# A change to a kernel

A Trainium2 kernel in raw Bass. Each change is traced through the code before it is run; then its result is given, and at the end why.

## The inputs

The reference program's inputs, by name, type and shape:

~~~text
L0_attn_x: float32 [1, 2048, 128]
L0_attn_Wq: float32 [16, 128]
L0_attn_bq: float32 [16]
L0_attn_Wk: float32 [16, 128]
L0_attn_bk: float32 [16]
L0_attn_Wv: float32 [128, 128]
L0_attn_bv: float32 [128]
L0_attn_gamma: float32 [1]
L0_ffn_gate_w: float32 [128, 64]
L0_ffn_gate_bias: float32 [64]
L0_ffn_all_gate_proj: float32 [64, 128, 96]
L0_ffn_all_up_proj: float32 [64, 128, 96]
L0_ffn_all_down_proj: float32 [64, 96, 128]
L0_ffn_sh_gate: float32 [128, 192]
L0_ffn_sh_up: float32 [128, 192]
L0_ffn_sh_down: float32 [192, 128]
L1_attn_W_off: float32 [128, 64]
L1_attn_b_off: float32 [64]
L1_attn_W_attn: float32 [128, 32]
L1_attn_b_attn: float32 [32]
L1_attn_W_out: float32 [128, 128]
L1_attn_b_out: float32 [128]
L1_ffn_gate_w: float32 [8, 128]
L1_ffn_gate_up_proj: float32 [8, 1024, 128]
L1_ffn_down_proj: float32 [8, 128, 512]
~~~

## The kernel

This version passes the check below. Parts that the changes do not touch are left out, as marked.

~~~python
import math
from contextlib import ExitStack
import concourse.bass as bass
import numpy as np
from concourse import mybir
P = 128
T = 2048
NT = T // P
BANK = 512
CH = 512
NC = T // CH
H = 8
# ... lines 13 to 16 left out
KSC = KROWS + 3
EPS = 1e-5
E0, TOP0, SCALE0 = 64, 6, 2.5
# ... lines 20 to 33 stand in the diff
        out[name] = (at, at + n)
        at += n
    return out, at
FC, NF = columns(F32_COLS)
BC, NB = columns(BF_COLS)
def constants():
# ... lines 40 to 56 left out
    ud = np.zeros((P, P))
# ... lines 58 to 70 left out
    selw, sela, selb = np.zeros((P, 2, P)), np.zeros((P, 2, P)), np.zeros((P, 4, P))
    for m in range(2):
        selw[64 + 16 * m + p // 8, m, p] = 1
        sela[32 + 16 * m + p // 8, m, p] = 1
# ... lines 75 to 87 stand in the diff
            return stack.enter_context(nc.sbuf_tensor(name, shape, dt))
        sems = {}
        def sem(name):
            if name not in sems:
                sems[name] = ctx.enter_context(nc.semaphore(name))
            return sems[name]
# ... lines 94 to 104 stand in the diff
        half = sb("half", [P, NT])
        wvt = sb("wvt", [P, P])
# ... lines 107 to 113 left out
        bol = sb("bol", [P, 2 * HP])
        wout = sb("wout", [P, P])
# ... lines 116 to 121 stand in the diff
            return CF[:, s + lo:(s + hi if hi else e)]
        def cb(name, lo=0, hi=None):
            s, e = BC[name]
            return CB[:, s + lo:(s + hi if hi else e)]
        def bank(b, n=1):
            return PS[:, b * BANK:(b + n) * BANK]
# ... lines 128 to 145 left out
        flow = ExitStack()
        PB = [sb(f"PB{i}", [P, HG, CH], f32, flow) for i in range(3)]
# ... lines 148 to 155 stand in the diff
        MK = sb("MK", [P, 2, SUB0, T], f32, moe_mem)
        SL = [sb(f"SL{i}", [P, CH], f32, moe_mem) for i in range(2)]
        SU = [sb(f"SU{i}", [P, CH], f32, moe_mem) for i in range(2)]
        HF = [sb(f"HF{i}", [P, CH], f32, moe_mem) for i in range(2)]
        top8 = sb("top8", [P, NT, 8], f32, moe_mem)
        rsum = sb("rsum", [P, NT], f32, moe_mem)
# ... lines 162 to 165 left out
        sc = sb("sc", [P, NT, E0], f32, moe_mem)
        bs = sb("bs", [P, NT, E0], f32, moe_mem)
# ... lines 168 to 173 stand in the diff
        ix = [sb(f"ix{i}", [P, NT, HP], f32, lk) for i in range(4)]
        iint = sb("iint", [P, NT, HP], mybir.dt.int32, lk)
# ... lines 176 to 181 left out
        PR = [sb(f"PR{i}", [P, T], f32, lk) for i in range(2)]
        dx = sb("dx", [P, 8], f32, lk)
# ... lines 184 to 190 stand in the diff
        N_PAIRS = len(ROUNDS) * PER_ROUND
        def pair_of(u):
# ... lines 193 to 195 left out
        def pair_banks(u):
            return bank(2 * (u % 3), 2)
        def units(slots):
# ... lines 199 to 205 stand in the diff
            m["n_body"] = len(m["body"])
            m["n_pro"] = len(m["pro"])
# ... lines 208 to 211 left out
        def _(sp):
            def load(dst, src, name="loaded"):
                sp.dma_start(dst, src).then_inc(sem(name), 16)
# ... lines 215 to 224 left out
            load(wol[:, :], a["wol"], "rest_loaded")
            load(bol[:, :], a["bol"].partition_broadcast(P), "rest_loaded")
# ... lines 227 to 244 stand in the diff
                sub, nb, npro, n = m["sub"], m["n_body"], m["n_pro"], m["halves"] // 2
                load_masks(l, 0, 0, mask_dram)
                load_masks(l, 0, 1, mask_dram)
                with sp.Fori(1, n) as it:
                    for h in range(2):
                        sp.wait_ge(sem(f"w_split{l}_{h}"), it * sub)
                        load_weights(l, it, h, weights)
                    for h in range(2):
                        sp.wait_ge(sem(f"h_ready{l}"), npro + (it - 1) * nb + (h + 1) * nb // 2)
                        load_masks(l, it, h, mask_dram)
                sp.sem_inc(sem(f"w_loaded{l}_0"), 16)
            sp.dma_start(WR[:, 2 * SUB0 - 2:2 * SUB0, :], a["wsh"]).then_inc(sem("wsh_loaded"), 16)
            load_weights(0, 0, 0, a["w0"])
            sp.wait_ge(sem("wsh_split"), 2)
            load_weights(0, 0, 1, a["w0"])
            sp.wait_ge(sem("mask_t0"), 4)
# ... lines 261 to 276 stand in the diff
        @block.tensor
        def _(pe):
            mm = nc.tensor.matmul
            ident = cf("ident")
            def transpose_norm(l):
# ... lines 282 to 288 stand in the diff
            pe.wait_ge(sem("xt_ready"), NC)
            pe.wait_ge(sem("qkv_loaded"), 64)
# ... lines 291 to 321 left out
            for tp in range(NT // 2):
                if tp >= 2:
                    pe.wait_ge(sem("bound_ready"), tp - 1)
                for tt in range(2):
                    for g in range(G):
                        for j in range(HG):
                            r = slice(32 * j, 32 * j + KROWS)
                            t = 2 * tp + tt
                            at = (4 * (tp % 2) + j) * BANK + (2 * g + tt) * P
# ... lines 331 to 339 left out
            def scores(u):
# ... lines 341 to 356 left out
            def values(u):
# ... lines 358 to 362 left out
                at = (6 + rnd % 2) * BANK
                for j in range(HG):
                    last = mm(PS[32 * j:32 * j + 32, at + q.start:at + q.stop], VS[:, n, g * HG + j, :],
                              PB[u // 2 % 3][:, 2 * (j % 2) + j // 2, q], start=(n == 0 and part == 0), stop=(n == NT - 1),
                              skip_group_check=True)
# ... lines 368 to 389 left out
            def masks_back(l, src, n):
                pe.wait_ge(sem(f"mask_ready{l}"), 1)
                for t in range(NT):
                    last = nc.tensor.transpose(PS[0:n, t * P:(t + 1) * P], src[:, t, 0:n], ident)
                last.then_inc(sem(f"mask_psum{l}"), 1)
            def moe(l):
                m = MOE[l]
                nb, npro = m["n_body"], m["n_pro"]
                gu, down_done, taken = sem(f"gu_done{l}"), sem(f"down_done{l}"), sem(f"su_done{l}")
# ... lines 399 to 409 left out
                def run(seq, base, due, it=None, first=False):
                    due = list(due)
                    for k, (slot, c) in enumerate(seq):
                        if it is not None and c == 0:
                            h, i = divmod(slot, m["sub"])
                            pe.wait_ge(sem(f"w_split{l}_{h}"), it * m["sub"] + i + 1)
                        if not (first and k < 2):
                            pe.wait_ge(taken, base + k - 1)
                        x = slice(c * CH, (c + 1) * CH)
                        for i in range(2):
                            o, w = bank(2 * (k % 2) + i), slice(i * P, (i + 1) * P)
                            mm(o, WL[:, slot, w], XH[:, x], start=True, stop=False)
                            mm(o, WH[:, slot, w], XL[:, x], start=False, stop=False)
                            last = mm(o, WH[:, slot, w], XH[:, x], start=False, stop=True)
                        last.then_inc(gu, 1)
                        due.append((slot, c))
                        if len(due) > 3:
# ... lines 427 to 441 stand in the diff
            def moe_back(l):
                for q in range(NC):
                    pe.wait_ge(sem("yt_ready"), NC * l + q + 1)
                    for t in range(4 * q, 4 * q + 4):
                        last = nc.tensor.transpose(PS[:, t * P:(t + 1) * P], YT[:, t * P:(t + 1) * P], ident)
                    last.then_inc(sem("y_psum"), 1)
# ... lines 448 to 469 left out
            for f, (kind, i) in enumerate(fills):
                base = 4 if f % 2 == 0 else 0
# ... lines 472 to 490 left out
            for t in range(NT):
                o = PS[:, 4 * BANK + t * P:4 * BANK + (t + 1) * P]
                mm(o, PR[0][:, t * P:(t + 1) * P], cw[:, :], start=True, stop=False)
                last = mm(o, PR[1][:, t * P:(t + 1) * P], cw[:, :], start=False, stop=True)
                if t % 4 == 3:
# ... lines 496 to 505 stand in the diff
            def norm_out(l):
                for q in range(NC):
                    act.wait_ge(sem("xt_psum"), NC * l + q + 1)
                    nc.scalar.copy(XT[:, q * CH:(q + 1) * CH], bank(q)).then_inc(sem("xt_ready"), 1)
            norm_out(0)
            for i in range(4):
                for step in range(2):
# ... lines 513 to 518 left out
                    nc.scalar.copy(TB[i % 3][:, :], F[i][:, :]).then_inc(sem("part_ready"), 1)
# ... lines 520 to 537 left out
            def weights_leading(slot, name):
                nc.scalar.copy(WH[:, slot, :], WR[:, slot, :]).then_inc(sem(name), 1)
# ... lines 540 to 549 left out
            def moe(l):
                m = MOE[l]
                nb, npro = m["n_body"], m["n_pro"]
                def leading(u, buf, first=False):
# ... lines 554 to 556 left out
                    nc.scalar.copy(HH[buf][:, :], HF[buf % 2][:, :]).then_inc(sem(f"hh_ready{l}"), 1)
                def run(seq, base, it=None, first=False):
                    for k in range(len(seq)):
                        act.wait_ge(sem(f"gu_done{l}"), base + k + 1)
                        if not (first and k < 2):
                            act.wait_ge(sem(f"su_done{l}"), base + k - 1)
                        A(SL[k % 2][:, :], bank(2 * (k % 2)), ACT.Silu).then_inc(sem(f"silu_done{l}"), 1)
                        if not (first and k < 1):
                            leading(base + k - 1, (k - 1) % 4, first and k < 5)
                        if it is not None:
                            for half, i, due in splits(m, k):
                                if i == 0:
                                    act.wait_ge(sem(f"w_loaded{l}_{half}"), (it + 2 - half) * 16)
# ... lines 570 to 583 stand in the diff
                for q in range(NC):
                    nc.scalar.copy(YT[:, q * CH:(q + 1) * CH], bank(4 + q)).then_inc(sem("yt_ready"), 1)
# ... lines 586 to 588 left out
            A(TS[:, :, 64:96], TS[:, :, 64:96], ACT.Exp).then_inc(sem("exps_ready"), 1)
            act.wait_ge(sem("ts_psum"), 1)
            nc.scalar.copy(TI[:, :], PS[0:64, 0:T]).then_inc(sem("ti_ready"), 1)
            nc.scalar.copy(TW[64:96, :], PS[64:96, 0:T]).then_inc(sem("ti_ready"), 1)
            for m, f in ((0, 3), (1, 8)):
                act.wait_ge(sem("expand_psum"), f)
# ... lines 595 to 607 stand in the diff
            def norm_scale(l):
                pool.wait_ge(sem("moments_ready"), l + 1)
                gp.tensor_scalar(rstd[:, :], moments[:, :, 1], EPS, None, ALU.add).then_inc(sem("var_ready"), 1)
# ... lines 611 to 616 stand in the diff
            pool.wait_ge(sem("pool_zero"), 2)
# ... lines 618 to 624 stand in the diff
                    sem(done_name), 1)
            def split_x(l):
                pool.wait_ge(sem("xt_ready"), NC * (2 * l + 2))
                gp.tensor_copy(XH[:, :], XT[:, :]).then_inc(sem("x_hi"), 1)
                pool.wait_ge(sem("x_hi"), l + 1)
                gp.tensor_tensor(XL[:, :], XT[:, :], XH[:, :].bitcast(f32), ALU.subtract).then_inc(sem("x_split"), 1)
            def split_first(l):
                for i in range(MOE[l]["sub"]):
                    weights_rest(i, f"w_hi{l}", i + 1, f"w_split{l}_0")
            def moe(l):
                m = MOE[l]
                nb, npro, sub = m["n_body"], m["n_pro"], m["sub"]
                def run(seq, base, it=None, first=False):
# ... lines 638 to 644 stand in the diff
                            pool.wait_ge(sem(f"hl_ready{l}"), base + k - 1)
# ... lines 646 to 665 stand in the diff
            split_x(0)
            split_first(0)
            moe(0)
            norm_scale(2)
# ... lines 670 to 679 stand in the diff
            TS_, TT, STT = v.tensor_scalar, v.tensor_tensor, v.scalar_tensor_tensor
            def after(ins, name, n):
                ins.then_inc(sem(name), 1)
                dve.wait_ge(sem(name), n)
            def norm(l):
# ... lines 685 to 687 left out
                for t in range(NT):
                    last = v.bn_aggr(moments[:, t, :], stats[:, t, :])
# ... lines 690 to 696 stand in the diff
            norm(0)
# ... lines 698 to 703 stand in the diff
                TS_(F[i][:, :], bank(4 * ((i + 1) % 2), 4), bqk[:, i:i + 1], 1.0 if i < 2 else 0.2 / math.sqrt(DQK),
                    ALU.add, ALU.mult).then_inc(sem("f_ready"), 1)
            dve.wait_ge(sem("v_psum"), 1)
            dve.wait_ge(sem("pool_zero"), 5)
            TT(VS[:, :, :, 0:DV], bank(4, 4).rearrange("p (t h d) -> p t h d", h=H, d=DV),
               bvb[:, :].rearrange("p (h d) -> p h d", d=DV).unsqueeze(1).to_broadcast([P, NT, H, DV]),
               ALU.add).then_inc(sem("v_ready"), 1)
            targets = [KS[0], KS[1], QS[0], QS[1]]
            def split(i):
                sel = cf("ksel") if i < 2 else cf("qsel")
                dve.wait_ge(sem("part_ready"), 2 * i + 1)
                STT(F[i][:, :], TB[i % 3][:, :], sel[:, 0:1], F[i][:, :], ALU.mult, ALU.add).then_inc(sem("rest1_ready"), 1)
# ... lines 716 to 761 left out
            dve.wait_ge(sem("xs_ready"), 1)
# ... lines 763 to 773 left out
            norm(1)
            def masks_out(l, n):
# ... lines 776 to 795 stand in the diff
            TS_(sc[:, :, :], sc[:, :, :], SCALE0, None, ALU.mult).then_inc(sem("mask_ready0"), 1)
            masks_out(0, E0)
            def moe(l):
                m = MOE[l]
                nb, npro = m["n_body"], m["n_pro"]
                def rest_of(u, buf, first=False):
# ... lines 802 to 804 left out
                    TT(HL[buf][:, :], HF[buf % 2][:, :], HH[buf][:, :].bitcast(f32), ALU.subtract).then_inc(sem(f"hl_ready{l}"), 1)
                def run(seq, base, first=False):
                    for k in range(len(seq)):
                        dve.wait_ge(sem(f"silu_done{l}"), base + k + 1)
                        if not (first and k < 2):
                            dve.wait_ge(sem(f"h_ready{l}"), base + k - 1)
# ... lines 811 to 824 stand in the diff
                    last = v.tensor_copy(X[:, 4 * q:4 * q + 4, :], bank(q).rearrange("p (t c) -> p t c", c=P))
                    last.then_inc(sem(f"x_moe{l}"), 1)
                dve.wait_ge(sem(f"x_moe{l}"), NC)
            moe(0)
            norm(2)
            dve.wait_ge(sem("xt_ready"), 2 * NC + 1)
            TS_(dx[:, :], cf("amask"), XT[:, 0:1], None, ALU.mult).then_inc(sem("dx_ready"), 1)
# ... lines 832 to 834 left out
            lg = OL[:, :, HP:2 * HP].rearrange("p t (h k) -> p t h k", k=PT)
# ... lines 836 to 871 left out
            for m in range(2):
# ... lines 873 to 879 left out
                STT(AW[:, :], bank(4 if f % 2 == 0 else 0, 4), cf("aval"), WE[:, :], ALU.is_equal, ALU.mult).then_inc(
# ... lines 881 to 884 left out
                TT(PR[m][:, :], bank(4 if f % 2 == 0 else 0, 4), AW[:, :], ALU.mult).then_inc(sem("expanded_dve"), 1)
            dve.wait_ge(sem("xs_ready"), 2)
            for q in range(NC):
                dve.wait_ge(sem("lookup_psum"), q + 1)
                last = TT(X[:, 4 * q:4 * q + 4, :], XS[:, 4 * q:4 * q + 4, :],
                          bank(4 + q).rearrange("p (t c) -> p t c", c=P), ALU.add)
            after(last, "x_lookup", 1)
# ... lines 892 to 909 stand in the diff
    d = {"x": f["L0_attn_x"].reshape(T, P), "consts": constants()}
    wqk, bqk = np.zeros((P, 4, P), np.float32), np.zeros((P, 4), np.float32)
# ... lines 912 to 923 left out
    def weights(gate, up, down, halves):
        parts = [gate.reshape(P, halves, -1, P), up.reshape(P, halves, -1, P),
                 down.reshape(halves, -1, P, P).transpose(2, 0, 1, 3)]
        return np.concatenate(parts, 3).transpose(1, 0, 2, 3)
# ... lines 928 to 932 left out
                       np.pad(f["L0_ffn_sh_down"], ((0, pad), (0, 0))), 1)[0]
    d["wol"] = np.concatenate([f["L1_attn_W_off"][:, 0::2], f["L1_attn_W_attn"]], 1)
# ... lines 935 to 943 stand in the diff
    from concourse.bass_utils import run_bass_kernel_spmd as run
    nc = bacc.Bacc("TRN2", target_bir_lowering=False, num_devices=1)
# ... lines 946 to 953 left out
~~~

## The check

Each version is built for the chip and then run in the instruction-level simulator with its race detector on. The run must end, and the outputs must be finite and agree with the reference within bounds. A version can fail by a data race, a semaphore race, a deadlock, NaN or inf, wrong values, a read of memory that it has not written, or a refusal by the build. The simulator fills memory that was never written with NaN and refuses most reads of bytes that still belong to an earlier tile.

## Change 1, to the kernel above

~~~diff
--- before.py
+++ after.py
@@ -20,14 +20,16 @@
 E1, TOP1 = 8, 2
 HP, PT = 32, 4
 SUB0 = 3
-SUB1 = 4
 HALVES0 = E0 * 96 // P // SUB0
-HALVES1 = E1
+I1 = 512
+XW = P + 1 + 2 * E1
+TILES1 = (T * TOP1 + E1 * (P - 1)) // P
+NXG = 8
 SEGMENTS0 = [(s, p0, p1, e) for s in range(SUB0) for e in range(4)
              for p0, p1 in [(max(96 * e - 128 * s, 0), min(96 * (e + 1) - 128 * s, 128))] if p0 < p1]
 F32_COLS = [("ident", P), ("ksel", 2), ("qsel", 2), ("bval", 1), ("aval", 1), ("pmask", 2), ("selx", P), ("amask", 8),
-            ("bdmask", 64), ("vx", P), ("vy", P), ("ones", P), ("selw", 2 * P)]
-BF_COLS = [("identb", P), ("ud", P), ("selb", 4 * P), ("sela", 2 * P)]
+            ("bdmask", 64), ("vx", P), ("vy", P), ("ones", P), ("selw", 2 * P), ("k16", NT), ("tri", E1 * E1), ("tileno", TILES1), ("own", TILES1), ("tok", NT + 1)]
+BF_COLS = [("identb", P), ("ud", P), ("selb", 4 * P), ("sela", 2 * P), ("before", P), ("onesb", P)]
 def columns(cols):
     at, out = 0, {}
     for name, n in cols:
@@ -75,13 +77,21 @@
     for k in range(4):
         selb[8 * k + p // 16, k, p] = 1
     c["selw"], c["sela"], c["selb"] = selw.reshape(P, -1), sela.reshape(P, -1), selb.reshape(P, -1)
+    c["k16"] = np.tile(P * np.arange(NT), (P, 1))
+    c["tri"] = np.tile(np.tril(np.ones((E1, E1))).reshape(1, -1), (P, 1))
+    c["tileno"] = np.tile(np.arange(TILES1), (P, 1))
+    c["own"] = P * np.arange(TILES1)[None, :] + p[:, None] + 1
+    c["tok"] = P * np.arange(NT + 1)[None, :] + p[:, None]
+    c["before"] = p[:, None] < p[None, :]
+    c["onesb"] = np.ones((P, P))
     return np.concatenate([np.asarray(c[n], np.float32) for n, _ in F32_COLS + BF_COLS], 1)
 def build(nc, a, out):
-    f32, bf16, f32r = mybir.dt.float32, mybir.dt.bfloat16, mybir.dt.float32r
+    f32, bf16, f32r, i32 = mybir.dt.float32, mybir.dt.bfloat16, mybir.dt.float32r, mybir.dt.int32
     ALU, ACT, AX = mybir.AluOpType, mybir.ActivationFunctionType, mybir.AxisListType
     ds = bass.ds
     mask0_dram = nc.dram_tensor("mask0_scratch", (E0, T), f32, kind="Internal").ap()
-    mask1_dram = nc.dram_tensor("mask1_scratch", (E1, T), f32, kind="Internal").ap()
+    slots_dram = nc.dram_tensor("slots_scratch", (TILES1 * P, XW), f32, kind="Internal").ap()
+    sums_dram = [nc.dram_tensor(f"sums_scratch{i}", (T + P, P), f32, kind="Internal").ap() for i in range(2)]
     ctx = ExitStack()
     with ctx:
         def sb(name, shape, dt=f32, stack=ctx):
@@ -94,11 +104,11 @@
         CF = sb("CF", [P, NF])
         CB = sb("CB", [P, NB], bf16)
         X = sb("X", [P, NT, P])
-        XN = sb("XN", [P, NT, P])
+        XN = sb("XN", [P, NT, XW])
         XS = sb("XS", [P, NT, P])
         XT = sb("XT", [P, T])
         YT = sb("YT", [P, T])
-        WR = sb("WR", [P, 2 * SUB1, 3 * P])
+        WR = sb("WR", [P, 2 * SUB0, 3 * P])
         stats = sb("stats", [P, NT, 6])
         moments = sb("moments", [P, NT, 2])
         rstd = sb("rstd", [P, NT])
@@ -116,6 +126,7 @@
         boutb = sb("boutb", [P, P])
         gw1 = sb("gw1", [P, E1])
         small = sb("small", [P, 8, NT * H])
+        padrow = sb("padrow", [P, XW])
         PS = ctx.enter_context(nc.psum_tensor("PS", [P, 8 * BANK], f32))
         def cf(name, lo=0, hi=None):
             s, e = FC[name]
@@ -148,8 +159,8 @@
         flow.close()
         att.close()
         weight_mem = ExitStack()
-        WH = sb("WH", [P, 2 * SUB1, 3 * P], f32r, weight_mem)
-        WL = sb("WL", [P, 2 * SUB1, 3 * P], f32r, weight_mem)
+        WH = sb("WH", [P, 2 * SUB0, 3 * P], f32r, weight_mem)
+        WL = sb("WL", [P, 2 * SUB0, 3 * P], f32r, weight_mem)
         moe_mem = ExitStack()
         XH = sb("XH", [P, T], f32r, moe_mem)
         XL = sb("XL", [P, T], f32r, moe_mem)
@@ -168,6 +179,36 @@
         rp = sb("rp", [P, NT, E0], f32, moe_mem)
         MT = YT
         moe_mem.close()
+        weight_mem.close()
+        late = ExitStack()
+        W1GU = sb("W1GU", [P, E1, 2 * I1], f32, late)
+        W1D = sb("W1D", [P, E1, I1 // P, P], f32, late)
+        pr1 = sb("pr1", [P, NT, E1], f32, late)
+        key1 = sb("key1", [P, NT, E1], f32, late)
+        mask1 = sb("mask1", [P, NT, E1], f32, late)
+        MB = sb("MB", [P, NT + 1, E1], bf16, late)
+        top1 = sb("top1", [P, NT, 8], f32, late)
+        rsum1 = sb("rsum1", [P, NT], f32, late)
+        passed = sb("passed", [P, E1, NT], f32, late)
+        prod = sb("prod", [P, E1, E1], f32, late)
+        ntile = sb("ntile", [P, E1], f32, late)
+        upto = sb("upto", [P, E1], f32, late)
+        base = sb("base", [P, E1], f32, late)
+        over = sb("over", [1, TILES1, E1], f32, late)
+        eidf = sb("eidf", [1, TILES1], f32, late)
+        eid = sb("eid", [1, TILES1], i32, late)
+        slot = sb("slot", [P, NT, TOP1], i32, late)
+        sparse = ExitStack()
+        XG = [sb(f"XG{i}", [P, XW], f32, sparse) for i in range(NXG)]
+        XTT = [sb(f"XTT{i}", [P, P], f32, sparse) for i in range(2)]
+        WB = [sb(f"WB{i}", [P, 2 * I1], f32, sparse) for i in range(2)]
+        SG = [sb(f"SG{i}", [P, I1], f32, sparse) for i in range(2)]
+        HT = [sb(f"HT{i}", [P, I1], f32, sparse) for i in range(2)]
+        YO = [sb(f"YO{i}", [P, P], f32, sparse) for i in range(4)]
+        hits = sb("hits", [P, 2, E1], f32, sparse)
+        wslot = sb("wslot", [P, 4], f32, sparse)
+        BS = sb("BS", [P, NT, P], f32, sparse)
+        sparse.close()
         lk = ExitStack()
         OL = sb("OL", [P, NT, 2 * HP], f32, lk)
         TS = sb("TS", [P, NT, 3 * HP], f32, lk)
@@ -184,7 +225,7 @@
         BD = sb("BD", [P, 2, P], f32, lk)
         cw = sb("cw", [P, P], f32, lk)
         lk.close()
-        weight_mem.close()
+        late.close()
         block = ctx.enter_context(nc.Block())
         ROUNDS = [(c, g) for c in range(NC) for g in range(G)]
         PER_ROUND = 2 * NT
@@ -199,7 +240,6 @@
             return [(s, c) for s in slots for c in range(NC)]
         MOE = {
             0: dict(sub=SUB0, halves=HALVES0, pro=units([SUB0 * 2 - 2, SUB0 * 2 - 1])),
-            1: dict(sub=SUB1, halves=HALVES1, pro=[]),
         }
         for m in MOE.values():
             m["body"] = units(range(2 * m["sub"]))
@@ -227,18 +267,20 @@
             load(wout[:, :], a["wout"], "rest_loaded")
             load(boutb[:, :], a["bout"].partition_broadcast(P), "rest_loaded")
             load(gw1[:, :], a["gw1"], "rest_loaded")
+            sp.wait_ge(sem("pad_ready"), 2)
+            sp.dma_start(slots_dram.rearrange("(j p) c -> p j c", p=P),
+                         padrow[:, :].unsqueeze(1).to_broadcast([P, TILES1, XW])).then_inc(sem("padded"), 16)
+            sp.dma_start(sums_dram[1].rearrange("(t p) c -> p t c", p=P),
+                         padrow[:, 0:P].unsqueeze(1).to_broadcast([P, NT + 1, P])).then_inc(sem("padded"), 16)
+            sp.dma_start(sums_dram[0][T:T + P, :], padrow[:, 0:P]).then_inc(sem("padded"), 16)
             def load_weights(l, it, h, weights):
                 sub = MOE[l]["sub"]
                 sp.dma_start(WR[:, h * sub:(h + 1) * sub, :], weights[ds(it * 2 + h, 1)].squeeze(0)).then_inc(
                     sem(f"w_loaded{l}_{h}"), 16)
             def load_masks(l, it, h, mask_dram):
                 k = it * 2 + h
-                if l == 0:
-                    for s, p0, p1, e in SEGMENTS0:
-                        sp.dma_start(MK[p0:p1, h, s, :], mask_dram[ds(k * 4 + e, 1), :].to_broadcast([p1 - p0, T])
-                                     ).then_inc(sem(f"m_loaded{l}_{h}"), 16)
-                else:
-                    sp.dma_start(MK[:, h, 0, :], mask_dram[ds(k, 1), :].to_broadcast([P, T])
+                for s, p0, p1, e in SEGMENTS0:
+                    sp.dma_start(MK[p0:p1, h, s, :], mask_dram[ds(k * 4 + e, 1), :].to_broadcast([p1 - p0, T])
                                  ).then_inc(sem(f"m_loaded{l}_{h}"), 16)
             def moe_loads(l, weights, mask_dram):
                 m = MOE[l]
@@ -261,16 +303,25 @@
             sp.dma_start(mask0_dram[:, :], MT[0:E0, :]).then_inc(sem("mask_stored0"), 16)
             sp.wait_ge(sem("mask_stored0"), 16)
             moe_loads(0, a["w0"], mask0_dram)
-            for h in range(2):
-                sp.wait_ge(sem(f"w_split0_{h}"), (HALVES0 // 2 + 1 - h) * SUB0)
-            load_weights(1, 0, 0, a["w1"])
-            load_weights(1, 0, 1, a["w1"])
-            sp.wait_ge(sem("mask_t1"), 4)
-            sp.dma_start(mask1_dram[:, :], MT[0:E1, :]).then_inc(sem("mask_stored1"), 16)
-            sp.wait_ge(sem("mask_stored1"), 16)
-            moe_loads(1, a["w1"], mask1_dram)
+            sp.wait_ge(sem("x_moe0"), NC)
+            load(W1GU[:, :, :], a["w1gu"], "w1_loaded")
+            load(W1D[:, :, :, :], a["w1d"], "w1_loaded")
+            sp.wait_ge(sem("x_lookup"), 1)
+            sp.dma_start(sums_dram[0][0:T, :].rearrange("(t p) c -> p t c", p=P), X[:, :, :]).then_inc(sem("x_kept"), 16)
+            sp.wait_ge(sem("dispatched"), 16 * NT * TOP1)
+            for j in range(TILES1):
+                if j >= NXG:
+                    sp.wait_ge(sem(f"summed{j % 2}"), 16 * ((j - NXG) // 2 + 1))
+                sp.dma_start(XG[j % NXG][:, :], slots_dram[j * P:(j + 1) * P, :]).then_inc(sem(f"xg_loaded{j % NXG}"), 16)
+            for i in range(2):
+                sp.wait_ge(sem(f"summed{i}"), 16 * ((TILES1 + 1 - i) // 2))
             for q in range(NC):
-                sp.wait_ge(sem("x_moe1"), q + 1)
+                rows = slice(q * CH, (q + 1) * CH)
+                for i, dst in ((0, X), (1, BS)):
+                    sp.dma_start(dst[:, 4 * q:4 * q + 4, :], sums_dram[i][rows, :].rearrange("(t p) c -> p t c", p=P)
+                                 ).then_inc(sem(f"sums_back{q}"), 16)
+            for q in range(NC):
+                sp.wait_ge(sem("x_final"), q + 1)
                 sp.dma_start(out[q * CH:(q + 1) * CH, :].rearrange("(t p) c -> p t c", p=P),
                              X[:, 4 * q:4 * q + 4, :]).then_inc(sem("stored"), 16)
             sp.wait_ge(sem("stored"), 16 * NC)
@@ -282,7 +333,7 @@
                 for q in range(NC):
                     pe.wait_ge(sem("xn_ready"), NC * l + q + 1)
                     for t in range(4 * q, 4 * q + 4):
-                        last = nc.tensor.transpose(PS[:, t * P:(t + 1) * P], XN[:, t, :], ident)
+                        last = nc.tensor.transpose(PS[:, t * P:(t + 1) * P], XN[:, t, 0:P], ident)
                     last.then_inc(sem("xt_psum"), 1)
             pe.wait_ge(sem("cf_loaded"), 16)
             transpose_norm(0)
@@ -427,15 +478,10 @@
                             down(*due.pop(0), base + k - 3, (k + 1) % 4)
                     return due
                 pe.wait_ge(sem("x_split"), l + 1)
-                if l == 0:
-                    pe.wait_ge(sem("wsh_split"), 2)
-                    due = run(m["pro"], 0, [], first=True)
-                    with pe.Fori(0, m["halves"] // 2) as it:
-                        run(m["body"], npro + it * nb, due, it)
-                else:
-                    due = run(m["body"], 0, [], 0, first=True)
-                    with pe.Fori(1, m["halves"] // 2) as it:
-                        run(m["body"], it * nb, due, it)
+                pe.wait_ge(sem("wsh_split"), 2)
+                due = run(m["pro"], 0, [], first=True)
+                with pe.Fori(0, m["halves"] // 2) as it:
+                    run(m["body"], npro + it * nb, due, it)
                 total = npro + nb * m["halves"] // 2
                 for k, unit in ((3, m["body"][-3]), (2, m["body"][-2]), (1, m["body"][-1])):
                     down(*unit, total - k, 4 - k)
@@ -496,10 +542,51 @@
                     last.then_inc(sem("lookup_psum"), 1)
             transpose_norm(3)
             router(1, gw1[:, :], E1)
-            masks_back(1, sc, E1)
-            pe.wait_ge(sem("mask_t1"), 4)
-            moe(1)
-            moe_back(1)
+            counts = PS[:, 5 * BANK:5 * BANK + (NT + 1) * E1]
+            pe.wait_ge(sem("chosen"), 1)
+            mm(counts, cb("before"), MB[:, :, :].rearrange("p t e -> p (t e)"), start=True, stop=False, skip_group_check=True)
+            for t in range(NT):
+                last = mm(counts[:, (t + 1) * E1:].rearrange("p (t e) -> p t e", e=E1), cb("onesb"),
+                          MB[:, t, :].unsqueeze(1).to_broadcast([P, NT - t, E1]), start=False, stop=(t == NT - 1),
+                          skip_group_check=True)
+            last.then_inc(sem("counted"), 1)
+            def slots_turned(j):
+                pe.wait_ge(sem(f"xg_loaded{j % NXG}"), 16 * (j // NXG + 1))
+                if j >= 2:
+                    pe.wait_ge(sem("turned_out"), j - 1)
+                nc.tensor.transpose(PS[:, (j % 2) * P:(j % 2 + 1) * P], XG[j % NXG][:, 0:P], ident).then_inc(sem("turned"), 1)
+            def gate_up(j):
+                pe.wait_ge(sem("turned_out"), j + 1)
+                pe.wait_ge(sem("w_placed"), j + 1)
+                if j >= 2:
+                    pe.wait_ge(sem("hidden_done"), j - 1)
+                for i, name in ((0, "gate_done"), (1, "up_done")):
+                    at = (2 + 2 * (j % 2) + i) * BANK
+                    for k in range(I1 // P):
+                        w = slice(i * I1 + k * P, i * I1 + (k + 1) * P)
+                        last = mm(PS[:, at + k * P:at + (k + 1) * P], WB[j % 2][:, w], XTT[j % 2][:, :], start=True, stop=True)
+                    last.then_inc(sem(name), 1)
+            def down1(j, expert):
+                pe.wait_ge(sem("hidden_done"), j + 1)
+                if j >= 2:
+                    pe.wait_ge(sem("y_taken"), j - 1)
+                o = PS[:, BANK + (j % 2) * P:BANK + (j % 2 + 1) * P]
+                for k in range(I1 // P):
+                    last = mm(o, HT[j % 2][:, k * P:(k + 1) * P], W1D[:, ds(expert, 1), k, :].squeeze(1),
+                              start=(k == 0), stop=(k == I1 // P - 1))
+                last.then_inc(sem("y_done"), 1)
+            pe.wait_ge(sem("w1_loaded"), 32)
+            pe.wait_ge(sem("experts_known"), 1)
+            slots_turned(0)
+            slots_turned(1)
+            gate_up(0)
+            for j in range(TILES1):
+                expert = pe.value_load(eid[0:1, j:j + 1], min_val=0, max_val=E1 - 1)
+                if j + 1 < TILES1:
+                    gate_up(j + 1)
+                if j + 2 < TILES1:
+                    slots_turned(j + 2)
+                down1(j, expert)
         @block.scalar
         def _(act):
             A = nc.scalar.activation
@@ -570,14 +657,9 @@
                                     if not (first and due == 0):
                                         act.wait_ge(sem(f"down_done{l}"), base + due)
                                 weights_leading(half * m["sub"] + i, f"w_hi{l}")
-                if l == 0:
-                    run(m["pro"], 0, first=True)
-                    with act.Fori(0, m["halves"] // 2) as it:
-                        run(m["body"], npro + it * nb, it)
-                else:
-                    run(m["body"], 0, 0, first=True)
-                    with act.Fori(1, m["halves"] // 2) as it:
-                        run(m["body"], it * nb, it)
+                run(m["pro"], 0, first=True)
+                with act.Fori(0, m["halves"] // 2) as it:
+                    run(m["body"], npro + it * nb, it)
                 total = npro + nb * m["halves"] // 2
                 leading(total - 1, 3)
                 act.wait_ge(sem(f"down_done{l}"), total)
@@ -595,13 +677,25 @@
                 if m == 1:
                     act.wait_ge(sem("expanded_dve"), 3)
                 nc.scalar.copy(WE[:, :], bank(4 if (f - 1) % 2 == 0 else 0, 4)).then_inc(sem("expanded_act"), 1)
-            act.wait_ge(sem("w_loaded1_0"), 16)
-            for i in range(SUB1):
-                weights_leading(i, "w_hi1")
             norm_out(3)
             act.wait_ge(sem("router1_ready"), 1)
-            A(sc[:, :, 0:E1], sc[:, :, 0:E1], ACT.Exp).then_inc(sem("scores1_ready"), 1)
-            moe(1)
+            A(pr1[:, :, :], pr1[:, :, :], ACT.Exp).then_inc(sem("scores1_ready"), 1)
+            def weights_placed(j):
+                expert = act.value_load(eid[0:1, j:j + 1], min_val=0, max_val=E1 - 1)
+                if j >= 2:
+                    act.wait_ge(sem("up_done"), j - 1)
+                nc.scalar.copy(WB[j % 2][:, :], W1GU[:, ds(expert, 1), :].squeeze(1)).then_inc(sem("w_placed"), 1)
+            act.wait_ge(sem("w1_loaded"), 32)
+            act.wait_ge(sem("experts_known"), 1)
+            weights_placed(0)
+            weights_placed(1)
+            for j in range(TILES1):
+                act.wait_ge(sem("gate_done"), j + 1)
+                if j >= 2:
+                    act.wait_ge(sem("hidden_done"), j - 1)
+                A(SG[j % 2][:, :], bank(2 + 2 * (j % 2)), ACT.Silu).then_inc(sem("gate_silu"), 1)
+                if j + 2 < TILES1:
+                    weights_placed(j + 2)
         @block.gpsimd
         def _(pool):
             gp = nc.gpsimd
@@ -611,6 +705,7 @@
                 pool.wait_ge(sem("var_ready"), l + 1)
                 gp.tensor_tensor(rstd[:, :], rstd[:, :], half[:, :], ALU.pow).then_inc(sem("rstd_ready"), 1)
             gp.memset(half[:, :], -0.5).then_inc(sem("pool_zero"), 1)
+            gp.memset(padrow[:, :], 0.0).then_inc(sem("pad_ready"), 1)
             gp.memset(VS[:, :, :, 16:32], 0.0).then_inc(sem("pool_zero"), 1)
             gp.memset(hxy[:, :, :, :], 0.0).then_inc(sem("pool_zero"), 1)
             gp.memset(MR[:, :, :, :], 0.0).then_inc(sem("pool_zero"), 1)
@@ -618,7 +713,7 @@
             gp.memset(VS[:, :, :, 16:17], 1.0).then_inc(sem("pool_zero"), 1)
             norm_scale(0)
             pool.wait_ge(sem("xn_ready"), NC)
-            gp.tensor_tensor(XS[:, :, :], X[:, :, :], XN[:, :, :], ALU.add).then_inc(sem("xs_ready"), 1)
+            gp.tensor_tensor(XS[:, :, :], X[:, :, :], XN[:, :, 0:P], ALU.add).then_inc(sem("xs_ready"), 1)
             def weights_rest(slot, hi_name, hi_value, done_name):
                 pool.wait_ge(sem(hi_name), hi_value)
                 gp.tensor_tensor(WL[:, slot, :], WR[:, slot, :], WH[:, slot, :].bitcast(f32), ALU.subtract).then_inc(
@@ -638,7 +733,7 @@
                     for k, (slot, c) in enumerate(seq):
                         h, s = divmod(slot, sub)
                         if it is not None and c == 0 and s == 0:
-                            per = len(SEGMENTS0) if l == 0 else 1
+                            per = len(SEGMENTS0)
                             pool.wait_ge(sem(f"m_loaded{l}_{h}"), (it + 1) * 16 * per)
                         pool.wait_ge(sem(f"su_done{l}"), base + k + 1)
                         if not (first and k < 2):
@@ -646,20 +741,15 @@
                         if it is None:
                             ins = gp.tensor_copy(HF[k % 2][:, :], SU[k % 2][:, :])
                         else:
-                            mask = MK[:, h, s if l == 0 else 0, c * CH:(c + 1) * CH]
+                            mask = MK[:, h, s, c * CH:(c + 1) * CH]
                             ins = gp.tensor_tensor(HF[k % 2][:, :], SU[k % 2][:, :], mask, ALU.mult)
                         ins.then_inc(sem(f"h_ready{l}"), 1)
                         if it is not None:
                             for half, i, due in splits(m, k - 1):
                                 weights_rest(half * sub + i, f"w_hi{l}", (it * 2 + 2 - half) * sub + i + 1, f"w_split{l}_{half}")
-                if l == 0:
-                    run(m["pro"], 0, first=True)
-                    with pool.Fori(0, m["halves"] // 2) as it:
-                        run(m["body"], npro + it * nb, it)
-                else:
-                    run(m["body"], 0, 0, first=True)
-                    with pool.Fori(1, m["halves"] // 2) as it:
-                        run(m["body"], it * nb, it)
+                run(m["pro"], 0, first=True)
+                with pool.Fori(0, m["halves"] // 2) as it:
+                    run(m["body"], npro + it * nb, it)
             norm_scale(1)
             for i in range(2):
                 weights_rest(2 * SUB0 - 2 + i, "wsh_hi", i + 1, "wsh_split")
@@ -670,10 +760,21 @@
             pool.wait_ge(sem("x_moe0"), NC)
             gp.tensor_tensor(XS[:, :, :], X[:, :, :], boutb[:, :].unsqueeze(1).to_broadcast([P, NT, P]),
                              ALU.add).then_inc(sem("xs_ready"), 1)
-            split_first(1)
             norm_scale(3)
-            split_x(1)
-            moe(1)
+            pool.wait_ge(sem("padded"), 48)
+            pool.wait_ge(sem("x_kept"), 16)
+            pool.wait_ge(sem("rows_ready"), 3)
+            for t in range(NT):
+                for k in range(TOP1):
+                    gp.indirect_dma_start(slots_dram[:, :], bass.IndirectOffsetOnAxis(ap=slot[:, t, k:k + 1], axis=0),
+                                          XN[:, t, :], None).then_inc(sem("dispatched"), 16)
+            for j in range(TILES1):
+                pool.wait_ge(sem("y_taken"), j + 1)
+                if j >= 2:
+                    pool.wait_ge(sem(f"summed{j % 2}"), 16 * (j // 2))
+                gp.indirect_dma_start(sums_dram[j % 2][:, :],
+                                      bass.IndirectOffsetOnAxis(ap=XG[j % NXG][:, P:P + 1].bitcast(i32), axis=0),
+                                      YO[j % 4][:, :], None, compute_op=ALU.add).then_inc(sem(f"summed{j % 2}"), 16)
         @block.vector
         def _(dve):
             v = nc.vector
@@ -690,7 +791,7 @@
                 after(last, "moments_ready", l + 1)
                 dve.wait_ge(sem("rstd_ready"), l + 1)
                 for t in range(NT):
-                    last = TS_(XN[:, t, :], X[:, t, :], moments[:, t, 0:1], rstd[:, t:t + 1], ALU.subtract, ALU.mult)
+                    last = TS_(XN[:, t, 0:P], X[:, t, :], moments[:, t, 0:1], rstd[:, t:t + 1], ALU.subtract, ALU.mult)
                     if t % 4 == 3:
                         last.then_inc(sem("xn_ready"), 1)
             dve.wait_ge(sem("x_loaded"), 16)
@@ -698,6 +799,9 @@
             dve.wait_ge(sem("cb_loaded"), 16)
             dve.wait_ge(sem("cf_loaded"), 16)
             v.tensor_copy(CB[:, :], YT[:, 0:NB]).then_inc(sem("cb_ready"), 1)
+            v.tensor_copy(XN[:, :, P:P + 1].bitcast(i32), cf("tok", 0, NT).unsqueeze(2)).then_inc(sem("rows_ready"), 1)
+            dve.wait_ge(sem("pad_ready"), 1)
+            v.tensor_copy(padrow[:, P:P + 1].bitcast(i32), cf("tok", NT, NT + 1)).then_inc(sem("pad_ready"), 1)
             dve.wait_ge(sem("qkv_loaded"), 64)
             for i in range(4):
                 dve.wait_ge(sem("proj_done"), i + 1)
@@ -776,20 +880,22 @@
                 dve.wait_ge(sem(f"mask_psum{l}"), 1)
                 for q in range(NC):
                     v.tensor_copy(MT[0:n, q * CH:(q + 1) * CH], PS[0:n, q * BANK:(q + 1) * BANK]).then_inc(sem(f"mask_t{l}"), 1)
-            def choose(l, n, k, scores, key):
+            def choose(l, n, k, scores, key, top, left, total, flags=None):
                 for t in range(NT):
-                    last = v.max(top8[:, t, :], key[:, t, 0:n])
+                    last = v.max(top[:, t, :], key[:, t, 0:n])
                 after(last, f"top_step{l}", 1)
-                after(v.memset(top8[:, :, k:8], -3e38), f"top_step{l}", 2)
+                after(v.memset(top[:, :, k:8], -3e38), f"top_step{l}", 2)
                 for t in range(NT):
-                    last = v.match_replace(rp[:, t, 0:n], top8[:, t, :], key[:, t, 0:n], -1e30)
+                    last = v.match_replace(left[:, t, 0:n], top[:, t, :], key[:, t, 0:n], -1e30)
                 after(last, f"top_step{l}", 3)
-                after(TT(rp[:, :, 0:n], rp[:, :, 0:n], key[:, :, 0:n], ALU.not_equal), f"top_step{l}", 4)
-                after(TT(scores[:, :, 0:n], scores[:, :, 0:n], rp[:, :, 0:n], ALU.mult), f"top_step{l}", 5)
-                after(v.reduce_sum(rsum[:, :], scores[:, :, 0:n], AX.X), f"top_step{l}", 6)
+                after(TT(left[:, :, 0:n], left[:, :, 0:n], key[:, :, 0:n], ALU.not_equal), f"top_step{l}", 4)
+                if flags is not None:
+                    v.tensor_copy(flags, left[:, :, 0:n]).then_inc(sem("chosen"), 1)
+                after(TT(scores[:, :, 0:n], scores[:, :, 0:n], left[:, :, 0:n], ALU.mult), f"top_step{l}", 5)
+                after(v.reduce_sum(total[:, :], scores[:, :, 0:n], AX.X), f"top_step{l}", 6)
             dve.wait_ge(sem("scores0_ready"), 1)
             after(TT(bs[:, :, :], sc[:, :, :], gb0[:, :].unsqueeze(1).to_broadcast([P, NT, E0]), ALU.add), "keys_ready", 1)
-            choose(0, E0, TOP0, sc, bs)
+            choose(0, E0, TOP0, sc, bs, top8, rp, rsum)
             after(TS_(rsum[:, :], rsum[:, :], 1e-20, None, ALU.add), "top_step0", 7)
             after(v.reciprocal(rsum[:, :], rsum[:, :]), "top_step0", 8)
             after(TT(sc[:, :, :], sc[:, :, :], rsum[:, :].unsqueeze(2).to_broadcast([P, NT, E0]), ALU.mult), "top_step0", 9)
@@ -811,14 +917,9 @@
                         TT(SU[k % 2][:, :], bank(2 * (k % 2) + 1), SL[k % 2][:, :], ALU.mult).then_inc(sem(f"su_done{l}"), 1)
                         if not (first and k < 1):
                             rest_of(base + k - 1, (k - 1) % 4, first and k < 5)
-                if l == 0:
-                    run(m["pro"], 0, first=True)
-                    with dve.Fori(0, m["halves"] // 2) as it:
-                        run(m["body"], npro + it * nb)
-                else:
-                    run(m["body"], 0, first=True)
-                    with dve.Fori(1, m["halves"] // 2) as it:
-                        run(m["body"], it * nb)
+                run(m["pro"], 0, first=True)
+                with dve.Fori(0, m["halves"] // 2) as it:
+                    run(m["body"], npro + it * nb)
                 rest_of(npro + nb * m["halves"] // 2 - 1, 3)
                 for q in range(NC):
                     dve.wait_ge(sem("y_psum"), NC * l + q + 1)
@@ -892,18 +993,74 @@
             norm(3)
             dve.wait_ge(sem("router_psum1"), 1)
             lg = PS[:, 4 * BANK:4 * BANK + NT * E1].rearrange("p (t e) -> p t e", e=E1)
-            after(v.reduce_max(rsum[:, :], lg, AX.X), "r1_step", 1)
-            TT(sc[:, :, 0:E1], lg, rsum[:, :].unsqueeze(2).to_broadcast([P, NT, E1]), ALU.subtract).then_inc(sem("router1_ready"), 1)
+            v.memset(MB[:, NT, :], 0.0)
+            after(v.reduce_max(rsum1[:, :], lg, AX.X), "r1_step", 1)
+            TT(pr1[:, :, :], lg, rsum1[:, :].unsqueeze(2).to_broadcast([P, NT, E1]), ALU.subtract).then_inc(sem("router1_ready"), 1)
             dve.wait_ge(sem("scores1_ready"), 1)
-            after(v.reduce_sum(rsum[:, :], sc[:, :, 0:E1], AX.X), "r1_step", 2)
-            after(v.reciprocal(rsum[:, :], rsum[:, :]), "r1_step", 3)
-            after(TT(sc[:, :, 0:E1], sc[:, :, 0:E1], rsum[:, :].unsqueeze(2).to_broadcast([P, NT, E1]), ALU.mult), "r1_step", 4)
-            after(v.tensor_copy(bs[:, :, 0:E1], sc[:, :, 0:E1]), "r1_step", 5)
-            choose(1, E1, TOP1, sc, bs)
-            after(v.reciprocal(rsum[:, :], rsum[:, :]), "r1_step", 6)
-            TT(sc[:, :, 0:E1], sc[:, :, 0:E1], rsum[:, :].unsqueeze(2).to_broadcast([P, NT, E1]), ALU.mult).then_inc(sem("mask_ready1"), 1)
-            masks_out(1, E1)
-            moe(1)
+            after(v.reduce_sum(rsum1[:, :], pr1[:, :, :], AX.X), "r1_step", 2)
+            after(v.reciprocal(rsum1[:, :], rsum1[:, :]), "r1_step", 3)
+            after(TT(pr1[:, :, :], pr1[:, :, :], rsum1[:, :].unsqueeze(2).to_broadcast([P, NT, E1]), ALU.mult), "r1_step", 4)
+            after(v.tensor_copy(key1[:, :, :], pr1[:, :, :]), "r1_step", 5)
+            choose(1, E1, TOP1, pr1, key1, top1, mask1, rsum1, MB[:, 0:NT, :])
+            after(v.reciprocal(rsum1[:, :], rsum1[:, :]), "r1_step", 6)
+            TT(XN[:, :, P + 1 + E1:XW], pr1[:, :, :], rsum1[:, :].unsqueeze(2).to_broadcast([P, NT, E1]), ALU.mult).then_inc(
+                sem("rows_ready"), 1)
+            dve.wait_ge(sem("counted"), 1)
+            counts = PS[:, 5 * BANK:5 * BANK + (NT + 1) * E1].rearrange("p (t e) -> p t e", e=E1)
+            after(TT(passed[:, :, :], counts[:, NT, :].unsqueeze(2).to_broadcast([P, E1, NT]),
+                     cf("k16").unsqueeze(1).to_broadcast([P, E1, NT]), ALU.is_gt), "slot_step", 1)
+            after(v.reduce_sum(ntile[:, :], passed[:, :, :], AX.X), "slot_step", 2)
+            after(TT(prod[:, :, :], ntile[:, :].unsqueeze(1).to_broadcast([P, E1, E1]),
+                     cf("tri").rearrange("p (a b) -> p a b", b=E1), ALU.mult), "slot_step", 3)
+            after(v.reduce_sum(upto[:, :], prod[:, :, :], AX.X), "slot_step", 4)
+            TT(over[:, :, :], upto[0:1, :].unsqueeze(1).to_broadcast([1, TILES1, E1]),
+               cf("tileno")[0:1, :].unsqueeze(2).to_broadcast([1, TILES1, E1]), ALU.is_le)
+            after(TT(base[:, :], upto[:, :], ntile[:, :], ALU.subtract), "slot_step", 5)
+            v.reduce_sum(eidf[:, :], over[:, :, :], AX.X)
+            after(TS_(base[:, :], base[:, :], float(P), 1.0, ALU.mult, ALU.add), "slot_step", 6)
+            TS_(eid[:, :], eidf[:, :], E1 - 1.0, None, ALU.min).then_inc(sem("experts_known"), 1)
+            after(TT(key1[:, :, :], counts[:, 0:NT, :], base[:, :].unsqueeze(1).to_broadcast([P, NT, E1]), ALU.add),
+                  "slot_step", 7)
+            after(TT(XN[:, :, P + 1:P + 1 + E1], key1[:, :, :], mask1[:, :, :], ALU.mult), "slot_step", 8)
+            for t in range(NT):
+                last = v.max(top1[:, t, :], XN[:, t, P + 1:P + 1 + E1])
+            after(last, "slot_step", 9)
+            TS_(slot[:, :, :], top1[:, :, 0:TOP1], -1.0, None, ALU.add).then_inc(sem("rows_ready"), 1)
+            def turned_out(j):
+                dve.wait_ge(sem("turned"), j + 1)
+                if j >= 2:
+                    dve.wait_ge(sem("up_done"), j - 1)
+                v.tensor_copy(XTT[j % 2][:, :], PS[:, (j % 2) * P:(j % 2 + 1) * P]).then_inc(sem("turned_out"), 1)
+            def y_out(j):
+                dve.wait_ge(sem("y_done"), j + 1)
+                if j >= 4:
+                    dve.wait_ge(sem(f"summed{j % 2}"), 16 * ((j - 4) // 2 + 1))
+                TS_(YO[j % 4][:, :], PS[:, BANK + (j % 2) * P:BANK + (j % 2 + 1) * P], wslot[:, j % 4:j % 4 + 1], None,
+                    ALU.mult).then_inc(sem("y_taken"), 1)
+            turned_out(0)
+            turned_out(1)
+            for j in range(TILES1):
+                g = XG[j % NXG]
+                STT(hits[:, j % 2, :], g[:, P + 1:P + 1 + E1], cf("own", j, j + 1), g[:, P + 1 + E1:XW], ALU.is_equal,
+                    ALU.mult).then_inc(sem("slot_hits"), 1)
+                dve.wait_ge(sem("gate_silu"), j + 1)
+                dve.wait_ge(sem("up_done"), j + 1)
+                if j >= 2:
+                    dve.wait_ge(sem("y_done"), j - 1)
+                TT(HT[j % 2][:, :], bank(3 + 2 * (j % 2)), SG[j % 2][:, :], ALU.mult).then_inc(sem("hidden_done"), 1)
+                dve.wait_ge(sem("slot_hits"), j + 1)
+                v.reduce_sum(wslot[:, j % 4:j % 4 + 1], hits[:, j % 2, :], AX.X).then_inc(sem("slot_weight"), 1)
+                if j + 2 < TILES1:
+                    turned_out(j + 2)
+                if j >= 1:
+                    dve.wait_ge(sem("slot_weight"), j)
+                    y_out(j - 1)
+            dve.wait_ge(sem("slot_weight"), TILES1)
+            y_out(TILES1 - 1)
+            for q in range(NC):
+                dve.wait_ge(sem(f"sums_back{q}"), 32)
+                TT(X[:, 4 * q:4 * q + 4, :], X[:, 4 * q:4 * q + 4, :], BS[:, 4 * q:4 * q + 4, :], ALU.add).then_inc(
+                    sem("x_final"), 1)
 _OUT_SHAPE = (1, T, P)
 def _layout(i):
     f = {k: np.asarray(v) for k, v in i.items()}
@@ -935,9 +1092,8 @@
     d["bol"] = np.concatenate([f["L1_attn_b_off"][0::2], f["L1_attn_b_attn"]])
     d["wout"], d["bout"] = f["L1_attn_W_out"], f["L1_attn_b_out"]
     d["gw1"] = f["L1_ffn_gate_w"].T
-    gu = f["L1_ffn_gate_up_proj"].reshape(E1, 2, -1, P)
-    d["w1"] = weights(gu[:, 0].transpose(2, 0, 1).reshape(P, -1), gu[:, 1].transpose(2, 0, 1).reshape(P, -1),
-                      f["L1_ffn_down_proj"].transpose(0, 2, 1).reshape(-1, P), HALVES1)
+    d["w1gu"] = f["L1_ffn_gate_up_proj"].transpose(2, 0, 1)
+    d["w1d"] = f["L1_ffn_down_proj"].reshape(E1, P, I1 // P, P).transpose(3, 0, 2, 1)
     return {k: np.ascontiguousarray(v, np.float32) for k, v in d.items()}
 def kernel(**inputs):
     import concourse.bacc as bacc
~~~

### Trace

1. The diff in order.
   - Constants: `SUB1` and `HALVES1` go; `XW` = 128+1+16 = 145, `TILES1` = 5112//128 = 39, and new CF and CB columns appear.
   - DRAM: `slots_dram` [4992,145] and two `sums_dram` [2176,128].
   - SBUF: `XN` is widened, `WR`/`WH`/`WL` shrink, and `padrow`, a `late` stack and a `sparse` stack are added. `weight_mem` closes earlier.
   - SP: padding stores, `w1gu`/`w1d` loads, `x_kept`, the `XG` ring, and sums read back. The `w_split0` waits are removed.
   - PE: counting in bank 5, transposes in bank 0, gate/up in banks 2 to 5, down in bank 1.
   - ACT: `weights_placed` and Silu. Pool: scatter and accumulating scatter. DVE: slot arithmetic, `turned_out`, `y_out`, final add.
   - Layout: `w1gu`, `w1d`.

2. Are the constants consistent? BF columns total 128+128+512+256+128+128 = 1280, which fits `YT[:, 0:NB]`. The sum of ceil(n_e/128) is at most floor((4096+8*127)/128) = 39, so 39 tiles hold any routing. `k16` reaches 1920, below the largest count of 2048.

3. Does space hold? `late` is about 53.6 KiB/partition, with W1GU 32768 B and W1D 16384 B the main parts. `sparse` adds about 32 KiB. `lk` now sits above `late`, but its full list is not printed, so the total cannot be formed.

4. `padrow`: Pool memsets it (`pad_ready` 1). DVE waits 1, writes column P as int32 2048+p, and increments. SP waits 2. The three padding stores share `padded`, and Pool waits 48, their whole sum. Row j*128+p receives partition p of `padrow`, so pad indices inside one tile are distinct. Unwritten bytes: `sums_dram[1]` gets (16+1)*128 = 2176 rows, `sums_dram[0]` gets 128 pad rows plus T rows through `x_kept`. Everything later accumulated or read has a writer.

5. Does W1GU land on live bytes? It covers the old WH, WL and part of XH/XL. SP waits `x_moe0` >= NC. That follows `y_psum`, PE's back transposes and ACT's YT copies, which follow every down matmul and ACT's WH writes. Pool's last splits of WL run at `splits(m, k - 1)`; those before a later `h_ready` increment precede it on the strict FIFO. The body of `splits` is left out, so whether one falls after the last `h_ready` cannot be read. No finding is drawn from it.

6. Router and counting. `MB[:, NT, :]` is memset before the later DVE copy that increments `chosen`. The first matmul has start=True over 136 columns of bank 5, setting every column's bit; the sixteen others add. `before[p,i] = p<i` gives an exclusive prefix, and column NT gives totals. Bank 5 was last read by DVE in the lookup adds, before `norm(3)`.

7. Slot arithmetic. `passed` sums to ceil(count/128), `tri` gives the inclusive running sum `upto`, and `base` becomes 128*(upto-ntile)+1. `eidf` counts experts with upto <= j, and the min with 7 bounds unused tiles. `over` is read after the wait on `slot_step` 5, an increment of the DVE instruction behind it. `key1*mask1` leaves slot+1 at two places; `max` over eight values returns them, and minus one gives rows. `own` is 128j+p+1, matching slot+1. The weights pick out correctly, and a pad row yields weight 0.

8. Scatters. Pool waits `rows_ready` 3, all three DVE increments, and 32 dispatches write distinct rows; SP waits 512, their full sum. Accumulating tile j waits `summed{j%2}` at 16*(j//2): tile 2 waits 16, tile 38 waits 304. So two accumulates into one tensor never overlap, as the Trainium skill's DMA page demands of accumulating DMAs. Tokens within an expert tile are unique, so no index repeats.

9. Rings. `XG` slot 0 is refilled at j=8 after `summed0` >= 16, tile 0. At j=38 the wait is 16*(30//2+1) = 256, tile 30. `YO` at j=4 waits `summed0` 16. `HT` at j=2 waits `y_done` 1, `WB` at j=2 waits `up_done` 1, and `XTT` the same. All these SBUF rings close.

10. Is there a cycle? At trip j PE's `gate_up(j+1)` needs `turned_out` j+2 and `w_placed` j+2, both issued by trip j-1 on DVE and ACT (or the prologue). `slots_turned(j+2)` precedes `down1(j)`, and DVE reaches `turned_out(j+2)` after `hidden_done` j+1. `y_out(j-1)` needs `y_done` j, from PE's previous trip. No cycle appears.

11. Bank 0. `slots_turned(0)` writes columns 0:128 and `slots_turned(1)` columns 128:256 of the same bank. Does anything hold the second until DVE has read the first? The guard `if j >= 2` skips j=1, and only `xg_loaded1` is awaited. DVE starts `turned_out(0)` at `turned` >= 1. So PE's second transpose and DVE's first read are unordered in one bank and all four quadrants. From j=2 onward, `gate_up(j-1)` waits `turned_out` j first, so the previous read is over and bank 0 is ordered.

12. Bank 1. `down1(j)` writes `BANK + (j % 2) * P` after `hidden_done` >= j+1 and `y_taken` >= j-1. Take j=1: it waits `hidden_done` 2 and no `y_taken`. DVE in trip 1 issues the TT that gives `hidden_done` 2, then a small reduce, `turned_out(3)`, then `y_out(0)`, reading bank 1 columns 0:128. PE meanwhile runs four fp32 matmuls into columns 128:256 of bank 1. No wait separates them. At j=20, `down1(20)` waits only `y_taken` 19, that is tile 18, while `y_out(19)` reads the other half. At j=38 it is the same with `y_out(37)`. The halves are disjoint in bytes but share bank and quadrants.

13. Does disjointness in columns excuse it? The Trainium skill's PSUM page says any two engines on one bank × 32-partition quadrant collide, disjoint columns included, and that software must guard by bank. Gate and up, by contrast, take whole banks: ACT reads bank 2 while PE writes bank 3, and tile j+2 waits `hidden_done` j+1.

14. Remaining places. Layout: `w1gu` is (P, E1, 1024) with gate first, as the removed `gu[:, 0]` had it; `w1d` is (128, E1, 4, 128), matching `W1D[:, expert, k, :]`. The final add waits `sums_back{q}` at 32, both loads.

15. Weighing. The arithmetic, the DRAM scatters and the SBUF rings close. The open places are bank 0 at the prologue (tiles 0 and 1) and bank 1 at every tile from j=1, where a PE write and a DVE read share a bank with nothing ordering them. Bank 0 is met first. The space total and `splits` stay unseen and rank below. The forecast is a PSUM bank conflict, unless the check looks only at overlapping bytes.

Verdict before the run: it fails with a data race (chance of passing: 30 in 100).

### Result

The version failed with a data race.

~~~text
PsumBankConflict: PSUM bank conflict (core 0): DVE READ(PS) and the earlier PE WRITE(PS) both use PSUM bank 0, partitions 0-31, and nothing orders them: the earlier instruction is PE instruction #4385 and engine DVE is only synchronized with PE instructions through #4384.
Prior Instruction I-4170 :  PE Matmult wait:S[xg_loaded1]>=16 out=[dt.float32@PS_set+128:[[4096, 128], [1, 128]]] in=[dt.float32@CF_set:[[1151, 128], [1, 128]], dt.float32@XG1_set:[[145, 128], [1, 128]]] start_tensor_calc=True stop_tensor_calc=True is_transpose=True tile_size=(128, 128) tile_position=(0, 0)  update:S[turned]++1
Current Instruction I-9905 : DVE TensorCopy wait:S[turned]>=1 out=[dt.float32@XTT0_set:[[128, 128], [1, 128]]] in=[dt.float32@PS_set:[[4096, 128], [1, 128]]]  update:S[turned_out]++1
  Fi
~~~

## Trying a fix

Step 11 found this fault: PE #4385 is the second transpose, guarded by `xg_loaded1` alone, and DVE I-9905 is `turned_out(0)` in the same bank 0, synchronized only through #4384. Step 12's bank 1 has the same slip. The message is cut after "Fi".

~~~diff
--- before.py
+++ after.py
@@ -555,5 +555,5 @@
                 if j >= 2:
                     pe.wait_ge(sem("turned_out"), j - 1)
-                nc.tensor.transpose(PS[:, (j % 2) * P:(j % 2 + 1) * P], XG[j % NXG][:, 0:P], ident).then_inc(sem("turned"), 1)
+                nc.tensor.transpose(bank(6 * (j % 2))[:, 0:P], XG[j % NXG][:, 0:P], ident).then_inc(sem("turned"), 1)
             def gate_up(j):
                 pe.wait_ge(sem("turned_out"), j + 1)
@@ -571,5 +571,5 @@
                 if j >= 2:
                     pe.wait_ge(sem("y_taken"), j - 1)
-                o = PS[:, BANK + (j % 2) * P:BANK + (j % 2 + 1) * P]
+                o = bank(1 + 6 * (j % 2))[:, 0:P]
                 for k in range(I1 // P):
                     last = mm(o, HT[j % 2][:, k * P:(k + 1) * P], W1D[:, ds(expert, 1), k, :].squeeze(1),
@@ -1031,10 +1031,10 @@
                 if j >= 2:
                     dve.wait_ge(sem("up_done"), j - 1)
-                v.tensor_copy(XTT[j % 2][:, :], PS[:, (j % 2) * P:(j % 2 + 1) * P]).then_inc(sem("turned_out"), 1)
+                v.tensor_copy(XTT[j % 2][:, :], bank(6 * (j % 2))[:, 0:P]).then_inc(sem("turned_out"), 1)
             def y_out(j):
                 dve.wait_ge(sem("y_done"), j + 1)
                 if j >= 4:
                     dve.wait_ge(sem(f"summed{j % 2}"), 16 * ((j - 4) // 2 + 1))
-                TS_(YO[j % 4][:, :], PS[:, BANK + (j % 2) * P:BANK + (j % 2 + 1) * P], wslot[:, j % 4:j % 4 + 1], None,
+                TS_(YO[j % 4][:, :], bank(1 + 6 * (j % 2))[:, 0:P], wslot[:, j % 4:j % 4 + 1], None,
                     ALU.mult).then_inc(sem("y_taken"), 1)
             turned_out(0)
~~~

Transposes alternate between banks 0 and 6, down results between 1 and 7. The waits `turned_out` j-1 and `y_taken` j-1 then cover the last read of the same bank. Banks 6 and 7 were last read by the lookup adds before `norm(3)`, and gate/up keeps 2 to 5. No wait or SBUF byte is added, so no cycle arises. The remaining risk is a later fault in the accumulating scatters or the final sums, never reached so far. Chance of passing: 77 in 100.

The patched version passed the check.

The pass confirms that the patched version has no unordered pair left in these banks for the simulator. It was not run on a chip. The patch cures the fault: each parity has its own bank, and the printed waits cover reuse. It adds no wait and gives up no overlap, taking only banks 6 and 7. The bank 1 hunks were never run alone, so their need is read from the code and not proven by a run.

## Why change 1 failed

The rule comes from the Trainium skill's PSUM page: two engines on one bank and quadrant must be ordered, disjoint columns included. The older `transpose_norm` kept it by incrementing `xt_psum` once, after the last transpose of a bank.

A run on a chip can go wrong too: the page reports `PSUM_COLLISION`, status 1004 and wrong reads when such accesses overlap in time. Whether these two overlap in time on hardware was not tested.

The trace in hindsight. The forecast was right. Step 11 decided it, naming the pair that the message prints. Step 12's second fault, `down1(j)` against `y_out(j-1)` in bank 1, also stands in the code. The patched version does not have it; in the failing version it was not reached, as the check stopped earlier.

Step 3 is false: "`late` is about 53.6 KiB/partition". The printed shapes add up to 54088 B, about 52.8 KiB.

The pass of the patched version settles, for the simulator, the space doubt of step 3 and the `splits` doubt of step 5, which rested on left-out lines.

To carry over. When a PSUM double buffer is made of two column ranges, check whether both lie in one bank and quadrant, and whether every read of one half by another engine is ordered with the producer's write of the other. A guard such as `if j >= 2:` protects only the same half.
